# A change to a kernel

A Trainium2 kernel in raw Bass. Each change is traced through the code before it is run; then its result is given, and at the end why.

## The inputs

From the reference program:

~~~python
kernel_name = 'mk_adaln_ffn_d1_seqx_r4_8b305b'
~~~

The reference program's inputs, by name, type and shape:

~~~text
x: float32 [128, 64, 1024]
cond_128: float32 [128, 128]
L0_cond_W0: float32 [128, 128]
L0_cond_b0: float32 [128]
L0_cond_W1: float32 [128, 128]
L0_cond_b1: float32 [128]
L0_cond_W2: float32 [128, 8]
L0_cond_b2: float32 [8]
L0_cond_weight: float32 [8, 64, 64, 1]
L0_cond_bias_k: float32 [8, 64]
L0_ffn_base_W: float32 [1024, 1024]
L0_ffn_router_W: float32 [8, 1024]
L0_ffn_lora_A: float32 [8, 1024, 16]
L0_ffn_lora_B: float32 [8, 16, 1024]
~~~

## The kernel

This version passes the check below. Parts that the changes do not touch are left out, as marked.

~~~python
# ... lines 1 to 7 stand in the diff
    P = 128
    PAR = P // C
    NT = B // PAR
    NP = NT // 2
    K = bias_k.shape[0]
    E, R, _ = lora_b.shape
    ER = E * R
    SD = ER + E
    BANK = 512
    HALF = 4
    WP = 2
    NC = D // P
    CP = C // 2
    SCALING = 32 / 16
    TOP = 2
    B11, B21, T3, T1, T2, T4, B22 = range(7)
    BLOCK = HALF * BANK
    SIDE0 = 7 * BLOCK
    WCOLS = SIDE0 + NC * SD
    LEAD = SD
    HEAD = BANK - LEAD
    A11, A12, S3, S2, S1, A22, S4 = range(7)
    x_t = x.rearrange("(t b) c d -> t (b c) d", b=PAR)
# ... lines 31 to 37 stand in the diff
            return ctx.enter_context(nc.semaphore(name))
        top = [16512]
        def place(name, cols, dt=f32, parts=P):
            at = top[0]
            top[0] += -(-cols * 4 // 32) * 32
            return at, nc.alloc_sbuf_tensor_at(name, [parts, cols], dt, offset=at)
        def over(name, cols, at, dt=f32, parts=P):
            return nc.alloc_sbuf_tensor_at(name, [parts, cols], dt, offset=at)
        w_hi_at, w_hi = place("w_hi", WCOLS, f32r)
        w_lo_at, w_lo = place("w_lo", WCOLS, f32r)
        _, lb_hi = place("lb_hi", D, f32r)
        lb_lo_at, lb_lo = place("lb_lo", D, f32r)
        x_sb = [place(f"x_sb{m}", D)[1] for m in range(2)]
        ya_at, ya = place("ya", 4 * BANK)
        s1_at, s1 = place("s1", BANK)
        s2_at, s2 = place("s2", BANK)
        op_at, op_hi, op_lo = [], [], []
        for n, o in enumerate(("a11", "a12", "s3", "s2", "s1", "a22", "s4")):
            at, hi = place(f"{o}_hi", BANK, f32r)
            op_at.append(at)
            op_hi.append(hi)
            op_lo.append(place(f"{o}_lo", BANK, f32r)[1])
        out_at, out_sb = [], []
        for k in range(2):
            pair = [place(f"out_sb{k}{s}", D) for s in range(2)]
            out_at.append(pair[0][0])
            out_sb.append([t for _, t in pair])
        p1_at, p1 = place("p1", BANK + SD)
        u2_at, u2 = place("u2", BANK)
        mix_w = [place(f"mix_w{m}", P)[1] for m in range(2)]
        bias_sb = [place(f"bias_sb{m}", P)[1] for m in range(2)]
        _, ident = place("ident", P)
        side_b_at, side_b = place("side_b", SD)
        mid_at, mid = place("mid", ER)
        _, mid_hi = place("mid_hi", P, f32r)
        _, mid_lo = place("mid_lo", P, f32r)
        _, logits = place("logits", E)
        _, neg_max = place("neg_max", 1)
        _, beats2 = place("beats", 2 * E * E)
        _, ties2 = place("ties", E * E)
        _, earlier2 = place("earlier", E * E)
        _, rank = place("rank", E)
        _, chosen = place("chosen", E)
        _, exps = place("exps", E)
        _, picked = place("picked", E)
        _, total = place("total", 1)
# ... lines 84 to 89 stand in the diff
        earlier = earlier2[:, :].rearrange("p (a b) -> p a b", a=E)
        w_raw = over("w_raw", WCOLS, w_lo_at)
        lb_raw = over("lb_raw", D, lb_lo_at)
        a_raw = over("a_raw", BLOCK, op_at[S2])
# ... lines 94 to 125 stand in the diff
        BASE = slice(LEAD, LEAD + BANK)
# ... lines 127 to 134 stand in the diff
        att_tr, att_t_ready, bias_mm, bias_ready, bias_out = (sem(n) for n in (
            "att_tr", "att_t_ready", "bias_mm", "bias_ready", "bias_out"))
        att_bc_mm, scaled_set, summed_set, bias_bc_mm, bias_set = (sem(n) for n in (
            "att_bc_mm", "scaled_set", "summed_set", "bias_bc_mm", "bias_set"))
        mix_set = [sem(f"mix_set{m}") for m in range(2)]
        w_hi_set = [sem(f"w_hi_set{n}") for n in range(7)]
        w_lo_set = [sem(f"w_lo_set{n}") for n in range(7)]
# ... lines 142 to 151 stand in the diff
        p1_mm, p2_mm, p7_mm, p6_mm, p5_mm, p4_mm, p3_mm = (sem(f"p{n}_mm") for n in (1, 2, 7, 6, 5, 4, 3))
        op_mm = {A11: p1_mm, A12: p2_mm, S3: p7_mm, S2: p6_mm, S1: p5_mm, A22: p4_mm, S4: p3_mm}
        op_hi_set = [sem(f"op_hi_set{n}") for n in range(7)]
        op_lo_set = [sem(f"op_lo_set{n}") for n in range(7)]
        s3_set, s2_set, s1_set, s4_set = sem("s3_set"), sem("s2_set"), sem("s1_set"), sem("s4_set")
        p1_kept, u2_ready = sem("p1_kept"), sem("u2_ready")
        u2_in22, u2_in12, u2_in21 = sem("u2_in22"), sem("u2_in12"), sem("u2_in21")
        route_step, exps_ready, side_b_kept = sem("route_step"), sem("exps_ready"), sem("side_b_kept")
        mid_tr, mid_hi_ready, mid_lo_ready = sem("mid_tr"), sem("mid_hi_ready"), sem("mid_lo_ready")
        up11_mm, up12_mm, up21_mm, up22_mm = (sem(f"up{n}_mm") for n in (11, 12, 21, 22))
        out11_p12, out11_up, out12_done = sem("out11_p12"), sem("out11_up"), sem("out12_done")
# ... lines 163 to 169 stand in the diff
            return isinstance(p, int) and p == NP - 1
        def over_pairs(eng, body):
            for p in range(2):
                body(p, p)
            with eng.Fori(1, NP // 2 - 1) as i:
                for k in range(2):
                    body(i * 2 + k, k)
            for p in range(NP - 2, NP):
                body(p, p % 2)
        def w_piece(blk, n):
            at = blk * BLOCK + n * BLOCK // WP
            return slice(None), slice(at, at + BLOCK // WP)
        def half_block(n):
            return slice(None), slice(n * BLOCK // WP, (n + 1) * BLOCK // WP)
        def y_block(h, s):
            at = (2 * h + s) * BANK
            return ya[:, at:at + BANK]
        OPERAND = {A11: y_block(0, 0), A12: y_block(1, 0), S3: y_block(0, 1), A22: y_block(1, 1),
                   S2: s2[:, :], S1: s1[:, :], S4: y_block(1, 0)}
        W_SIDE = (slice(None), slice(SIDE0, WCOLS))
        block = ctx.enter_context(nc.Block())
# ... lines 191 to 205 stand in the diff
            sp.dma_start(lb_raw[:, :], lora_b.rearrange("e r d -> (e r) d")).then_inc(lb_in, 16)
# ... lines 207 to 228 stand in the diff
                    if not (isinstance(p, int) and p < 2):
                        sp.wait_ge(out_stored[k][s], 8 * (p - k))
# ... lines 231 to 247 stand in the diff
                    if not last(p):
                        load_residual(p + 1, 1 - k)
                if not (isinstance(p, int) and p >= NP - 2):
                    for m in range(2):
                        load_x(p + 2, m)
            def store(p, k):
                sp.wait_ge(out11_up, p + 1)
                sp.wait_ge(out12_done, p + 1)
                sp.dma_start(out_rows[p, 0, :, :], out_sb[k][0][:, :]).then_inc(out_stored[k][0], 16)
                sp.wait_ge(out21_up, p + 1)
                sp.wait_ge(out22_up, p + 1)
                sp.dma_start(out_rows[p, 1, :, :], out_sb[k][1][:, :]).then_inc(out_stored[k][1], 16)
            over_pairs(sp, body)
            store(NP - 1, 1)
            for k in range(2):
                for s in range(2):
                    sp.wait_ge(out_stored[k][s], 16 * (NP // 2))
        @block.gpsimd
        def _(pool):
            nc.gpsimd.memset(ident[:, :], 0.0).then_inc(zeros_set, 1)
            nc.gpsimd.memset(earlier, 1.0).then_inc(zeros_set, 1)
            pool.wait_ge(zeros_set, 2)
            nc.gpsimd.affine_select(out=ident[:, :], in_=ident[:, :], compare_op=ALU.not_equal, fill=1.0,
# ... lines 271 to 273 left out
            for m in range(2):
                nc.gpsimd.memset(mix_w[m][:, :], 0.0).then_inc(zeros_set, 1)
# ... lines 276 to 291 left out
            def make_t4(n):
                pool.wait_ge(b_in, 16)
                pool.wait_ge(t2_made, n + 1)
                nc.gpsimd.tensor_tensor(w_raw[w_piece(T4, n)], b_raw[half_block(n)], w_raw[w_piece(T2, n)],
# ... lines 296 to 299 left out
            def sum_s2(n):
                pool.wait_ge(y_ready, 4 * n + 4)
                pool.wait_ge(s3_set, n + 1)
                if not first(n):
                    pool.wait_ge(op_lo_set[S2], n)
                nc.gpsimd.tensor_tensor(s2[:, :], y_block(0, 1), y_block(1, 1), ALU.add).then_inc(s2_set, 1)
            def sums_s1_s4(n):
                pool.wait_ge(s2_set, n + 1)
                if not first(n):
                    pool.wait_ge(op_lo_set[S1], n)
# ... lines 310 to 319 stand in the diff
            make_t4(1)
            sums_s1_s4(0)
            pool.wait_ge(lb_hi_set, 1)
            nc.gpsimd.tensor_tensor(lb_lo[:, :], lb_raw[:, :], lb_hi[:, :].bitcast(f32),
                                    ALU.subtract).then_inc(lb_lo_set, 1)
            def add_u2(p, k):
                pool.wait_ge(u2_ready, p + 1)
                pool.wait_ge(out22_p7, p + 1)
                for s, half, done in ((1, 1, u2_in22), (0, 1, u2_in12), (1, 0, u2_in21)):
                    pool.wait_ge(res_in[k][s], 8 * (p - k) + 16)
                    o = out_sb[k][s][:, half * BANK:(half + 1) * BANK]
                    nc.gpsimd.tensor_tensor(o, o, u2[:, :], ALU.add).then_inc(done, 1)
            def body(p, k):
# ... lines 333 to 358 stand in the diff
            pe.wait_ge(mlp_act, 1)
            nc.tensor.matmul(mlp_ps[0][:, 0:P], w1_sb, h1[:, :], start=True, stop=True).then_inc(mlp_mm, 1)
# ... lines 361 to 367 stand in the diff
                nc.tensor.matmul(att_bc[:, m * K:(m + 1) * K], pick_half[:, m * P:(m + 1) * P], att_n[:, :],
                                 start=True, stop=True).then_inc(att_bc_mm, 1)
            nc.tensor.transpose(mlp_ps[0][0:K, 0:B], att_n[:, :], ident[:, :]).then_inc(att_tr, 1)
# ... lines 371 to 391 stand in the diff
                mm = nc.tensor.matmul(y_ps[q % 2][:, j * P:(j + 1) * P], x_sb[m][:, c * P:(c + 1) * P],
                                      mix_w[m][:, :], start=True, stop=True)
                if j == HALF - 1:
                    mm.then_inc(mixed, 1)
# ... lines 396 to 404 stand in the diff
                pe.wait_ge(op_hi_set[o], p + 1)
                pe.wait_ge(op_lo_set[o], p + 1)
            def wait_block(p, blk, j):
                if first(p) and j % (HALF // WP) == 0:
                    pe.wait_ge(w_lo_set[blk], j // (HALF // WP) + 1)
            def product(o, blk, to, j, begin):
                at = blk * BLOCK + j * BANK
                for n, (y, w) in enumerate(SPLITS):
                    mm = nc.tensor.matmul(to[:, 0:BANK], y[o][:, j * P:(j + 1) * P], w[:, at:at + BANK],
# ... lines 414 to 416 left out
            def product_with_side(o, blk, to, j, half, begin):
                at = blk * BLOCK + j * BANK
                side = SIDE0 + (half * HALF + j) * SD
                for n, (y, w) in enumerate(SPLITS):
                    start, stop = (begin and j == 0 and n == 0), (j == HALF - 1 and n == 2)
                    nc.tensor.matmul(to[:, LEAD:BANK], y[o][:, j * P:(j + 1) * P], w[:, at:at + HEAD],
                                     start=start, stop=stop, skip_group_check=True)
                    tail = bass.AP(w[:, :].tensor, at + HEAD, [[WCOLS, P], [side - at - HEAD, 2], [1, SD]])
                    mm = nc.tensor.matmul(to[:, BANK:BANK + 2 * SD].rearrange("p (a n) -> p a n", a=2),
# ... lines 426 to 428 left out
            def transpose_mid(t):
                pe.wait_ge(route_step, ROUTE * t + ROUTE)
                nc.tensor.transpose(pd[:, 0:P], mid[:, :], ident[:, :]).then_inc(mid_tr, 1)
# ... lines 432 to 434 left out
            def up(half, to, begin, done):
                cols = slice(half * BANK, (half + 1) * BANK)
                for n, (m, w) in enumerate(((mid_hi, lb_hi), (mid_hi, lb_lo), (mid_lo, lb_hi))):
# ... lines 438 to 440 left out
            def body(p, k):
                def mixed_in(place, j):
                    q = place - 3 * first(p)
                    if not last(p) and 0 <= q < 4:
                        mix_chunk(p + 1, q, j)
                wait_operand(A11, p)
                if not first(p):
                    pe.wait_ge(out11_p12, p)
                    pe.wait_ge(route_step, 2 * ROUTE * p - ROUTE)
                for j in range(HALF):
                    wait_block(p, B11, j)
                    mm = product_with_side(A11, B11, pa, j, 0, True)
# ... lines 453 to 455 left out
                    if j == 1 and not first(p):
                        pe.wait_ge(out11_up, p)
                        transpose_mid(2 * p - 1)
                if not first(p):
                    wait_mid(2 * p - 1)
# ... lines 461 to 469 stand in the diff
                    wait_block(p, B21, j)
                    mm = product_with_side(A12, B21, pa, j, 1, False)
                    if j == HALF - 1:
                        mm.then_inc(p2_mm, 1)
# ... lines 474 to 480 stand in the diff
                for j in range(HALF):
                    wait_block(p, T3, j)
                    mm = product_with_side(S3, T3, pb, j, 0, True)
                    if j == HALF - 1:
# ... lines 485 to 487 left out
                if not first(p):
                    pe.wait_ge(out21_up, p)
                for j in range(HALF):
                    wait_block(p, T2, j)
                    mm = product(S2, T2, pd, j, True)
# ... lines 493 to 496 left out
                if not first(p):
                    pe.wait_ge(out22_up, p)
                for j in range(HALF):
                    wait_block(p, T1, j)
                    mm = product(S1, T1, pc, j, True)
# ... lines 502 to 509 left out
                for j in range(HALF):
                    wait_block(p, T4, j)
                    mm = product_with_side(A22, T4, pb, j, 1, False)
# ... lines 513 to 515 left out
                if first(p):
                    pe.wait_ge(lb_lo_set, 1)
                wait_mid(2 * p)
                up(0, pd, True, up11_mm)
                wait_operand(S4, p)
                pe.wait_ge(out22_p5, p + 1)
                for j in range(HALF):
                    wait_block(p, B22, j)
                    mm = product(S4, B22, pc, j, False)
# ... lines 525 to 527 left out
                up(1, pc, False, up12_mm)
            over_pairs(pe, body)
            pe.wait_ge(out11_up, NP)
            transpose_mid(2 * NP - 1)
            wait_mid(2 * NP - 1)
            up(0, pd, True, up21_mm)
            pe.wait_ge(out12_done, NP)
            up(1, pc, True, up22_mm)
        @block.scalar
        def _(act):
            nc.scalar.activation(warm[:, :], nc.const_aps.tensor(0.0, (P, 1)), ACT.Gelu)
# ... lines 539 to 550 stand in the diff
                    nc.scalar.copy(dst[:, :, b, :], summed[m][rows, :].rearrange("i (s c) -> i s c", s=2)
                                   ).then_inc(mix_set[m], 1)
            act.wait_ge(params_in, 16)
            act.wait_ge(mlp_mm, 1)
            nc.scalar.activation(h1[:, :], mlp_ps[1][:, 0:P], ACT.Gelu, bias=b0_sb).then_inc(mlp_act, 1)
            act.wait_ge(mlp_mm, 2)
            nc.scalar.activation(h2[:, :], mlp_ps[0][:, 0:P], ACT.Gelu, bias=b1_sb).then_inc(mlp_act, 1)
            nc.scalar.activation(warm[:, :], nc.const_aps.tensor(0.0, (P, 1)), ACT.Exp)
            act.wait_ge(att_step, 2)
            nc.scalar.activation(exps[:, :], att[:, :], ACT.Exp, bias=att_nm[:, :],
                                 accum_out=att_sum[:, :]).then_inc(att_exp, 1)
            act.wait_ge(att_tr, 1)
            nc.scalar.copy(att_t[:, :], mlp_ps[0][0:K, 0:B]).then_inc(att_t_ready, 1)
            act.wait_ge(bias_mm, 1)
            nc.scalar.copy(bias_rows[:, :], bias_ps).then_inc(bias_ready, 1)
# ... lines 566 to 580 stand in the diff
                act.wait_ge(set_by, count)
                if not first(p):
                    act.wait_ge(op_mm[o], p)
                nc.scalar.activation(op_hi[o][:, :], OPERAND[o], ACT.Copy).then_inc(op_hi_set[o], 1)
# ... lines 585 to 587 left out
            def split_mid(t, up_done, count):
                act.wait_ge(mid_tr, t + 1)
                if up_done is not None:
                    act.wait_ge(up_done, count)
                nc.scalar.activation(mid_hi[:, :], pd[:, 0:P], ACT.Copy).then_inc(mid_hi_ready, 1)
            def keep_p1(p):
                act.wait_ge(p1_mm, p + 1)
                if not first(p):
                    act.wait_ge(u2_ready, p)
# ... lines 597 to 604 stand in the diff
                keep_p1(0)
                act.wait_ge(b_in, 16)
                for n in range(WP):
                    take_hi(B21, n)
# ... lines 609 to 619 stand in the diff
                act.wait_ge(t1_made, WP)
                for n in range(WP):
                    act.wait_ge(t2_made, n + 1)
                    take_hi(T2, n)
# ... lines 624 to 632 stand in the diff
                split_mid(0, None, 0)
                for n in range(WP):
                    take_hi(B22, n)
# ... lines 636 to 643 stand in the diff
                split_high(S2, p, s2_set, p + 1)
                split_high(S1, p, s1_set, p + 1)
                split_mid(2 * p - 1, up12_mm, p)
                keep_p1(p)
                split_high(A22, p, y_ready, 4 * p + 4)
                split_high(S4, p, s4_set, p + 1)
                exponents(2 * p)
                if not last(p):
                    split_high(A11, p + 1, y_ready, 4 * p + 6)
                    split_high(S3, p + 1, s3_set, p + 2)
# ... lines 654 to 660 stand in the diff
        def _(dve):
            def take_lo(blk, n):
                dve.wait_ge(w_hi_set[blk], n + 1)
# ... lines 664 to 692 stand in the diff
            dve.wait_ge(bias_set, 2)
            def add_bias(n, q):
# ... lines 695 to 700 stand in the diff
                if h == 1 and not first(n):
                    dve.wait_ge(op_lo_set[A22], n)
                    dve.wait_ge(op_lo_set[S4], n)
                to = ya[:, 2 * h * BANK:2 * (h + 1) * BANK].rearrange("p (s j m r) -> p j s m r", s=2, j=HALF, m=2)
                nc.vector.tensor_tensor(to[:, :, :, m, :],
                                        y_ps[q % 2][:, :].rearrange("p (j s r) -> p j s r", j=HALF, s=2),
                                        bias_sb[m][:, :].rearrange("p (s r) -> p s r", s=2).unsqueeze(1).broadcast_to(
                                            [P, HALF, 2, C]),
                                        ALU.add).then_inc(y_ready, 1)
# ... lines 710 to 713 left out
            def route_logits(t, log):
                nc.vector.tensor_copy(logits[:, :], log).then_inc(route_step, 1)
                dve.wait_ge(route_step, ROUTE * t + 1)
                nc.vector.tensor_reduce(neg_max[:, :], logits[:, :], AX.X, ALU.max, negate=True).then_inc(route_step, 1)
            def route_choice(t):
                other = logits[:, :].unsqueeze(1).broadcast_to([P, E, E])
                own = logits[:, :].unsqueeze(2).broadcast_to([P, E, E])
# ... lines 721 to 723 left out
                nc.vector.tensor_tensor(beats[:, :, E:2 * E], ties, earlier, ALU.mult).then_inc(route_step, 1)
                dve.wait_ge(route_step, ROUTE * t + 5)
                nc.vector.tensor_reduce(rank[:, :], beats, AX.X, ALU.add).then_inc(route_step, 1)
                dve.wait_ge(route_step, ROUTE * t + 6)
                nc.vector.tensor_scalar(chosen[:, :], rank[:, :], float(TOP), None, ALU.is_lt).then_inc(route_step, 1)
            def route_weigh(t, raw):
                dve.wait_ge(route_step, ROUTE * t + 7)
                dve.wait_ge(exps_ready, t + 1)
                nc.vector.tensor_tensor(picked[:, :], exps[:, :], chosen[:, :], ALU.mult).then_inc(route_step, 1)
                dve.wait_ge(route_step, ROUTE * t + 8)
                nc.vector.tensor_reduce(total[:, :], picked[:, :], AX.X, ALU.add).then_inc(route_step, 1)
# ... lines 735 to 737 left out
                nc.vector.tensor_scalar(gate[:, :], picked[:, :], inv_total[:, :], SCALING,
                                        ALU.mult, ALU.mult).then_inc(route_step, 1)
                dve.wait_ge(route_step, ROUTE * t + 11)
                if not first(t):
                    dve.wait_ge(mid_tr, t)
                nc.vector.tensor_tensor(mid[:, :].rearrange("p (e r) -> p e r", e=E),
                                        raw.rearrange("p (e r) -> p e r", e=E),
                                        gate[:, :].unsqueeze(2).broadcast_to([P, E, R]),
                                        ALU.mult).then_inc(route_step, 1)
            def split_mid(t):
                dve.wait_ge(mid_hi_ready, t + 1)
                nc.vector.tensor_tensor(mid_lo[:, :], pd[:, 0:P], mid_hi[:, :].bitcast(f32),
                                        ALU.subtract).then_inc(mid_lo_ready, 1)
            def add_into(k, s, half, src, done):
                o = out_sb[k][s][:, half * BANK:(half + 1) * BANK]
                nc.vector.tensor_tensor(o, src, o, ALU.add).then_inc(done, 1)
# ... lines 754 to 757 left out
            add_bias(0, 3)
            dve.wait_ge(c_in, 16)
            dve.wait_ge(d_in, 16)
            for n in range(WP):
# ... lines 762 to 767 stand in the diff
                dve.wait_ge(u2_in12, p + 1)
                add_into(k, 0, 1, pc[:, :], out12_done)
            def finish_odd(p, k):
                dve.wait_ge(up21_mm, p + 1)
                dve.wait_ge(out21_p74, p + 1)
                add_into(k, 1, 0, pd[:, :], out21_up)
                dve.wait_ge(up22_mm, p + 1)
                dve.wait_ge(out22_p5, p + 1)
                add_into(k, 1, 1, pc[:, :], out22_up)
            def add_side_b(p):
                dve.wait_ge(p4_mm, p + 1)
                nc.vector.tensor_tensor(side_b[:, :], pb[:, SALL], p1[:, BANK:], ALU.add).then_inc(side_b_kept, 1)
# ... lines 780 to 783 left out
            def add_p7(p, k):
                dve.wait_ge(p7_mm, p + 1)
                dve.wait_ge(res_in[k][1], 8 * (p - k) + 16)
                add_into(k, 1, 1, pb[:, BASE], out22_p7)
            def make_u2(p):
                dve.wait_ge(p6_mm, p + 1)
                dve.wait_ge(p1_kept, p + 1)
                if not first(p):
                    dve.wait_ge(u2_in21, p)
                nc.vector.tensor_tensor(u2[:, :], pd[:, :], p1[:, 0:BANK], ALU.add).then_inc(u2_ready, 1)
            def add_p12(p, k):
                dve.wait_ge(res_in[k][0], 8 * (p - k) + 16)
                add_into(k, 0, 0, pa[:, BASE], out11_p12)
            def add_p5(p, k):
                dve.wait_ge(p5_mm, p + 1)
                dve.wait_ge(u2_in22, p + 1)
                add_into(k, 1, 1, pc[:, :], out22_p5)
            def add_up11_p74(p, k):
                dve.wait_ge(up11_mm, p + 1)
                dve.wait_ge(out11_p12, p + 1)
                add_into(k, 0, 0, pd[:, :], out11_up)
                dve.wait_ge(u2_in21, p + 1)
                add_into(k, 1, 0, pb[:, BASE], out21_p74)
            def first_body():
                for n in range(WP):
                    take_lo(B21, n)
# ... lines 810 to 815 stand in the diff
                dve.wait_ge(p2_mm, 1)
                route_logits(0, pa[:, SLOG])
                route_choice(0)
                route_weigh(0, pa[:, SMID])
# ... lines 820 to 827 left out
                for n in range(WP):
                    take_lo(T4, n)
# ... lines 830 to 833 left out
                split_low(S4, 0)
                add_bias(1, 1)
                split_low(A11, 1)
# ... lines 837 to 847 stand in the diff
                mixing = not last(p)
                finish_out12(p - 1, 1 - k)
                split_low(S2, p)
# ... lines 851 to 858 left out
                route_logits(2 * p, pa[:, SLOG])
# ... lines 860 to 862 left out
                route_weigh(2 * p, pa[:, SMID])
# ... lines 864 to 871 left out
                    add_bias(p + 1, 3)
                add_p12(p, k)
                split_mid(2 * p)
# ... lines 875 to 882 stand in the diff
            finish_odd(NP - 1, 1)
    return nc
def lay_out(np, x, cond_128, L0_cond_W0, L0_cond_b0, L0_cond_W1, L0_cond_b1, L0_cond_W2, L0_cond_b2, L0_cond_weight,
            L0_cond_bias_k, L0_ffn_base_W, L0_ffn_router_W, L0_ffn_lora_A, L0_ffn_lora_B):
    P = 128
# ... lines 888 to 899 stand in the diff
    import numpy as np
    import concourse.bacc as bacc
    from concourse.bass_utils import run_bass_kernel_spmd
    nc = bacc.Bacc("TRN2", target_bir_lowering=False, num_devices=1)
    arrays, args = {}, []
    for name, laid in lay_out(np, **{n: np.asarray(a) for n, a in inputs.items()}).items():
        a = np.ascontiguousarray(laid)
        arrays[f"in_{name}"] = a
        args.append(nc.dram_tensor(f"in_{name}", a.shape, mybir.dt.from_np(a.dtype), kind="ExternalInput").ap())
    shape = inputs['x'].shape
    args.append(nc.dram_tensor("out", shape, mybir.dt.float32, kind="ExternalOutput").ap())
    adaln_ffn_kernel(nc, *args)
    r = run_bass_kernel_spmd(nc, [arrays], core_ids=[0])
    return r.results[0]["out"]
~~~

## The check

Each version is built for the chip and then run in the instruction-level simulator with its race detector on. The run must end, and the outputs must be finite and agree with the reference within bounds. A version can fail by a data race, a semaphore race, a deadlock, NaN or inf, wrong values, a read of memory that it has not written, or a refusal by the build. The simulator fills memory that was never written with NaN and refuses most reads of bytes that still belong to an earlier tile.

## Change 1, to the kernel above

~~~diff
--- before.py
+++ after.py
@@ -1,7 +1,7 @@
 import concourse.bass as bass
 from concourse import mybir
 from contextlib import ExitStack
-def adaln_ffn_kernel(nc, x, params, b2, mix_t, mix_rows, bias_k, base_t, side, lora_b, out):
+def adaln_ffn_kernel(nc, x, params, mix_t, bias_k, base_t, side, lora_b, out):
     f32, f32r = mybir.dt.float32, mybir.dt.float32r
     ALU, ACT, AX = mybir.AluOpType, mybir.ActivationFunctionType, mybir.AxisListType
     B, C, D = x.shape
@@ -31,7 +31,6 @@
     x_rows = x.rearrange("(p b) (c s) d -> p s (b c) d", b=2 * PAR, s=2)
     out_rows = out.rearrange("(p b) (c s) d -> p s (b c) d", b=2 * PAR, s=2)
     bias_dram = nc.dram_tensor("bias_rows", [2, B * CP], f32)
-    agg_dram = nc.dram_tensor("agg_rows", [B, C * C], f32)
     ctx = ExitStack()
     with ctx:
         def sem(name):
@@ -84,6 +83,9 @@
         _, inv_total = place("inv_total", 1)
         _, gate = place("gate", E)
         _, warm = place("warm", 1)
+        _, mix_i = place("mix_i", C * K)
+        _, att_rows = place("att_rows", NT * K)
+        summed = [place(f"summed{m}", C)[1] for m in range(2)]
         assert top[0] <= 229344
         beats = beats2[:, :].rearrange("p (a b) -> p a b", a=E)
         ties = ties2[:, :].rearrange("p (a b) -> p a b", a=E)
@@ -94,32 +96,32 @@
         b_raw = over("b_raw", BLOCK, op_at[A22])
         c_raw = over("c_raw", BLOCK, w_hi_at + T2 * BLOCK * 4)
         d_raw = w_raw[:, B22 * BLOCK:(B22 + 1) * BLOCK]
-        agg = over("agg", C * C, w_hi_at + T4 * BLOCK * 4)
-        mix_k = over("mix_k", C * C, out_at[0], parts=K)
         mlp_at = op_at[A12]
         PCOLS = params.shape[1]
         mlp = over("mlp", PCOLS, mlp_at)
         cond_t, w0_sb, w1_sb = (mlp[:, n * P:(n + 1) * P] for n in range(3))
         w2_sb = mlp[:, 3 * P:3 * P + K]
         b0_sb, b1_sb = (mlp[:, 3 * P + K + n:3 * P + K + n + 1] for n in range(2))
+        b2_sb = mlp[:, 3 * P + K + 2:3 * P + 2 * K + 2]
         h1, h2 = (over(f"h{n}", P, mlp_at + (3 + n) * P * 4 + 256) for n in range(2))
-        mix_i = over("mix_i", C * K, p1_at)
-        scaled = [over(f"scaled{m}", C * K, at) for m, at in enumerate((u2_at, s1_at))]
-        summed = [over(f"summed{m}", C, side_b_at + m * C * 4) for m in range(2)]
+        scaled = over("scaled", C * K, u2_at)
         pick_row = over("pick_row", 2 * PAR * P, ya_at)
         pick_half = over("pick_half", 2 * PAR * C, ya_at + 2 * PAR * P * 4)
+        hot = over("hot", BANK, ya_at + 2 * PAR * (P + C) * 4, f32r)
+        parity = over("parity", P, s2_at)
+        parity2 = over("parity2", PAR, s2_at + P * 4)
+        own_tile = over("own_tile", NT, s2_at + 2 * P * 4)
+        att_spread = over("att_spread", NT * K, s1_at)
         att_t = over("att_t", B, mid_at, parts=K)
         bk_sb = over("bk_sb", C, mid_at + 512, parts=K)
         bias_rows = over("bias_rows_sb", C, mid_at + 768)
-        att, b2_sb, att_n, att_nm, att_sum = (over(f"att{n}", c, mid_at + 1024 + n * 32) for n, c in enumerate(
-            (K, K, K, 1, 1)))
+        att, att_n, att_nm, att_sum = (over(f"att{n}", c, mid_at + 1024 + n * 32) for n, c in enumerate(
+            (K, K, 1, 1)))
         pa = ctx.enter_context(nc.psum_tensor("pa", [P, 2 * BANK], f32))
         pb = ctx.enter_context(nc.psum_tensor("pb", [P, 2 * BANK], f32))
         pc = ctx.enter_context(nc.psum_tensor("pc", [P, BANK], f32))
         pd = ctx.enter_context(nc.psum_tensor("pd", [P, BANK], f32))
         y_ps = [ctx.enter_context(nc.psum_tensor(f"y_ps{h}", [P, BANK], f32)) for h in range(2)]
-        agg_ps = [pa[:, 0:BANK], pa[:, BANK:], pb[:, 0:BANK], pb[:, BANK:], pc[:, :], pd[:, :], pb[:, 0:BANK],
-                  pb[:, BANK:]]
         mlp_ps = y_ps
         att_bc = pc[:, 0:2 * K]
         bias_ps, bias_bc = pd[:, 0:C], pd[:, C:C + 2 * PAR * C]
@@ -127,8 +129,8 @@
         SMID = slice(LEAD + BANK, LEAD + BANK + ER)
         SLOG = slice(LEAD + BANK + ER, LEAD + BANK + SD)
         SALL = slice(LEAD + BANK, LEAD + BANK + SD)
-        params_in, b2_in, mix_i_in, mix_k_in, bk_in, side_in, lb_in = (sem(n) for n in (
-            "params_in", "b2_in", "mix_i_in", "mix_k_in", "bk_in", "side_in", "lb_in"))
+        params_in, mix_i_in, bk_in, side_in, lb_in = (sem(n) for n in (
+            "params_in", "mix_i_in", "bk_in", "side_in", "lb_in"))
         a_in, b_in, c_in, d_in = (sem(n) for n in ("a_in", "b_in", "c_in", "d_in"))
         zeros_set, consts_set, pick_set = sem("zeros_set"), sem("consts_set"), sem("pick_set")
         mlp_mm, mlp_act, att_step, att_exp = sem("mlp_mm"), sem("mlp_act"), sem("att_step"), sem("att_exp")
@@ -142,10 +144,10 @@
         t1_made, t2_made, t3_made, t4_made = (sem(f"t{n}_made") for n in (1, 2, 3, 4))
         side_hi_set, side_lo_set, lb_hi_set, lb_lo_set = (sem(n) for n in (
             "side_hi_set", "side_lo_set", "lb_hi_set", "lb_lo_set"))
-        agg_mm, agg_act, agg_out = sem("agg_mm"), sem("agg_act"), sem("agg_out")
+        spread_set, att_rows_mm, att_rows_set = sem("spread_set"), sem("att_rows_mm"), sem("att_rows_set")
+        hot_set = sem("hot_set")
         x_in = [sem(f"x_in{m}") for m in range(2)]
-        mix_w_in = [sem(f"mix_w_in{m}") for m in range(2)]
-        MIX_W = 16 * (PAR + 1)
+        bias_in = [sem(f"bias_in{m}") for m in range(2)]
         res_in = [[sem(f"res_in{k}{s}") for s in range(2)] for k in range(2)]
         out_stored = [[sem(f"out_stored{k}{s}") for s in range(2)] for k in range(2)]
         mixed, y_ready = sem("mixed"), sem("y_ready")
@@ -163,7 +165,6 @@
         out21_p74, out21_up = sem("out21_p74"), sem("out21_up")
         out22_p7, out22_p5, out22_up = sem("out22_p7"), sem("out22_p5"), sem("out22_up")
         ROUTE = 12
-        NA = C * C // BANK
         def first(p):
             return isinstance(p, int) and p == 0
         def last(p):
@@ -191,15 +192,12 @@
         @block.sync
         def _(sp):
             sp.dma_start(mlp[:, :], params).then_inc(params_in, 16)
-            sp.dma_start(b2_sb[:, :], b2.partition_broadcast(P)).then_inc(b2_in, 16)
+            sp.dma_start(mix_i[:, :], mix_t).then_inc(mix_i_in, 16)
+            sp.dma_start(bk_sb[:, :], bias_k).then_inc(bk_in, 16)
             sp.dma_start(a_raw[:, :], base_t[0, :, :]).then_inc(a_in, 16)
-            for b in range(PAR):
-                sp.dma_start(mix_i[b * C:(b + 1) * C, :], mix_t).then_inc(mix_i_in, 16)
-            sp.dma_start(bk_sb[:, :], bias_k).then_inc(bk_in, 16)
-            for m in range(2):
-                sp.dma_start(x_sb[m][:, :], x_t[m, :, :]).then_inc(x_in[m], 16)
-            sp.dma_start(mix_k[:, :], mix_rows).then_inc(mix_k_in, 16)
+            sp.dma_start(x_sb[0][:, :], x_t[0, :, :]).then_inc(x_in[0], 16)
             sp.dma_start(w_raw[W_SIDE], side).then_inc(side_in, 16)
+            sp.dma_start(x_sb[1][:, :], x_t[1, :, :]).then_inc(x_in[1], 16)
             sp.dma_start(c_raw[:, :], base_t[1, :, :]).then_inc(c_in, 16)
             sp.dma_start(d_raw, base_t[3, :, :]).then_inc(d_in, 16)
             sp.dma_start(b_raw[:, :], base_t[2, :, :]).then_inc(b_in, 16)
@@ -207,22 +205,12 @@
             def mixing_bias(t, m):
                 sp.dma_start(bias_sb[m][:, :].rearrange("p (s r) -> p s r", s=2),
                              bias_dram.rearrange("s (t r) -> t s r", t=NT)[t, :, :].partition_broadcast(P)
-                             ).then_inc(mix_w_in[m], 16)
-            def mixing_weights(t, m, rows):
-                for b in range(PAR):
-                    dst = mix_w[m][b * C:(b + 1) * C, :].rearrange("i (s b c) -> i s b c", s=2, b=PAR)
-                    r = PAR * t + b
-                    if rows is agg:
-                        src = agg[r:r + 1, :].rearrange("b (i s c) -> b i s c", i=C, s=2)
-                    else:
-                        src = agg_dram[r, :].rearrange("(i s c) -> i s c", i=C, s=2)
-                    sp.dma_start(dst[:, :, b, :], src).then_inc(mix_w_in[m], 16)
+                             ).then_inc(bias_in[m], 16)
             def next_x(n, m):
                 sp.wait_ge(y_ready, 4 * n + m - 1)
                 sp.dma_start(x_sb[m][:, :], x_t[2 * n + m, :, :]).then_inc(x_in[m], 16)
             def load_x(n, m):
                 next_x(n, m)
-                mixing_weights(2 * n + m, m, agg_dram)
                 mixing_bias(2 * n + m, m)
             def load_residual(p, k):
                 for s in range(2):
@@ -231,17 +219,11 @@
                     sp.dma_start(out_sb[k][s][:, :], x_rows[p, s, :, :]).then_inc(res_in[k][s], 16)
             for m in range(2):
                 next_x(1, m)
-            sp.wait_ge(agg_mm, NA)
             load_residual(0, 0)
-            sp.wait_ge(agg_act, NA)
-            for m in range(2):
-                mixing_weights(2 + m, m, agg)
             sp.wait_ge(bias_out, 16)
             for m in range(2):
                 mixing_bias(2 + m, m)
-            sp.dma_start(agg_dram.ap(), agg[:, :]).then_inc(agg_out, 16)
             load_residual(1, 1)
-            sp.wait_ge(agg_out, 16)
             def body(p, k):
                 if not first(p):
                     store(p - 1, 1 - k)
@@ -310,10 +292,20 @@
                 nc.gpsimd.tensor_tensor(s1[:, :], s2[:, :], y_block(0, 0), ALU.add).then_inc(s1_set, 1)
                 pool.wait_ge(op_lo_set[A12], n + 1)
                 nc.gpsimd.tensor_tensor(y_block(1, 0), y_block(1, 0), s2[:, :], ALU.subtract).then_inc(s4_set, 1)
+            def scale_mix(n, m):
+                if first(n - 1 if isinstance(n, int) else n):
+                    pool.wait_ge(att_rows_set, 1)
+                pool.wait_ge(summed_set, 2 * n + m)
+                nc.gpsimd.tensor_tensor(scaled[:, :].rearrange("p (c k) -> p c k", k=K),
+                                        mix_i[:, :].rearrange("p (c k) -> p c k", k=K),
+                                        att_rows[:, bass.ts(2 * n + m, K)].unsqueeze(1).broadcast_to(
+                                            [P, C, K]), ALU.mult).then_inc(scaled_set, 1)
             make_t1(0)
             sums(0)
             make_t1(1)
+            scale_mix(1, 0)
             make_t2(0)
+            scale_mix(1, 1)
             make_t2(1)
             sum_s2(0)
             make_t4(0)
@@ -333,26 +325,25 @@
                 if not last(p):
                     sums(p + 1)
                 add_u2(p, k)
+                mixes = not (isinstance(p, int) and p >= NP - 2)
+                if mixes:
+                    pool.wait_ge(u2_in21, p + 1)
+                    scale_mix(p + 2, 0)
                 if not last(p):
                     sum_s2(p + 1)
+                if mixes:
+                    scale_mix(p + 2, 1)
+                if not last(p):
                     sums_s1_s4(p + 1)
             over_pairs(pool, body)
         @block.tensor
         def _(pe):
             def keep_warm(times):
                 for _ in range(times):
-                    nc.tensor.transpose(pb[:, 0:P], ident[:, :], ident[:, :])
-            def mixing_kernels(n):
-                if n == 4:
-                    pe.wait_ge(scaled_set, 2)
-                elif n == 5:
-                    pe.wait_ge(bias_set, 2)
-                elif n >= 6:
-                    pe.wait_ge(agg_act, n - 3)
-                nc.tensor.matmul(agg_ps[n], att_t[:, :], mix_k[:, n * BANK:(n + 1) * BANK],
-                                 start=True, stop=True).then_inc(agg_mm, 1)
+                    nc.tensor.matmul(pb[:, 0:BANK], hot[:, 0:P], hot[:, :], start=True, stop=True)
+            pe.wait_ge(hot_set, 1)
             pe.wait_ge(consts_set, 1)
-            keep_warm(3)
+            keep_warm(2)
             pe.wait_ge(params_in, 16)
             nc.tensor.matmul(mlp_ps[1][:, 0:P], w0_sb, cond_t, start=True, stop=True).then_inc(mlp_mm, 1)
             keep_warm(1)
@@ -361,7 +352,7 @@
             keep_warm(1)
             pe.wait_ge(mlp_act, 2)
             nc.tensor.matmul(mlp_ps[1][:, 0:K], h2[:, :], w2_sb, start=True, stop=True).then_inc(mlp_mm, 1)
-            keep_warm(4)
+            keep_warm(3)
             pe.wait_ge(att_step, 4)
             pe.wait_ge(pick_set, 2)
             for m in range(2):
@@ -371,21 +362,18 @@
             pe.wait_ge(bk_in, 16)
             pe.wait_ge(att_t_ready, 1)
             nc.tensor.matmul(bias_ps, att_t[:, :], bk_sb[:, :], start=True, stop=True).then_inc(bias_mm, 1)
-            pe.wait_ge(mix_k_in, 16)
-            mixing_kernels(0)
+            keep_warm(1)
             pe.wait_ge(bias_ready, 1)
             for b in range(2 * PAR):
                 mm = nc.tensor.matmul(bias_bc[:, b * C:(b + 1) * C], pick_row[:, b * P:(b + 1) * P], bias_rows[:, :],
                                       start=True, stop=True)
             mm.then_inc(bias_bc_mm, 1)
+            keep_warm(2)
             def mix_chunk(n, q, j):
                 m, h = q % 2, q // 2
                 if h == 0 and j == 0:
                     pe.wait_ge(x_in[m], 16 * n + 16)
-                    if first(n):
-                        pe.wait_ge(mix_set[m], 2)
-                    else:
-                        pe.wait_ge(mix_w_in[m], MIX_W * n)
+                    pe.wait_ge(mix_set[m], PAR * n + PAR)
                 if j == 0 and not (first(n) and h == 0):
                     pe.wait_ge(y_ready, 4 * n + q - 1)
                 c = h * HALF + j
@@ -396,9 +384,10 @@
             for q in range(4):
                 for j in range(HALF):
                     mix_chunk(0, q, j)
-                if q < 3:
-                    mixing_kernels(q + 1)
-            pe.wait_ge(agg_act, 2)
+                if q == 1:
+                    pe.wait_ge(spread_set, 1)
+                    nc.tensor.matmul(pb[:, BANK:], parity[:, :], att_spread[:, :], start=True,
+                                     stop=True).then_inc(att_rows_mm, 1)
             pe.wait_ge(side_lo_set, 1)
             SPLITS = ((op_hi, w_hi), (op_hi, w_lo), (op_lo, w_hi))
             def wait_operand(o, p):
@@ -461,9 +450,6 @@
                     up(0, pd, True, up21_mm)
                     pe.wait_ge(out12_done, p)
                     up(1, pc, True, up22_mm)
-                else:
-                    for n in range(4, NA):
-                        mixing_kernels(n)
                 wait_operand(A12, p)
                 pe.wait_ge(p1_kept, p + 1)
                 for j in range(HALF):
@@ -474,7 +460,7 @@
                     mixed_in(1, j)
                 wait_operand(S3, p)
                 if first(p):
-                    pe.wait_ge(agg_act, NA)
+                    pe.wait_ge(att_rows_set, 1)
                 else:
                     pe.wait_ge(out21_p74, p)
                     pe.wait_ge(side_b_kept, p)
@@ -539,12 +525,12 @@
             def take_hi(blk, n):
                 nc.scalar.activation(w_hi[w_piece(blk, n)], b_raw[half_block(n)] if blk == B21 else
                                      w_raw[w_piece(blk, n)], ACT.Copy).then_inc(w_hi_set[blk], 1)
-            def take_agg(n):
-                act.wait_ge(agg_mm, n + 1)
-                nc.scalar.copy(agg[:, n * BANK:(n + 1) * BANK], agg_ps[n]).then_inc(agg_act, 1)
-            def place_mix(m):
-                act.wait_ge(zeros_set, 4)
-                act.wait_ge(summed_set, m + 1)
+            def place_mix(n, m):
+                act.wait_ge(summed_set, 2 * n + m + 1)
+                if first(n):
+                    act.wait_ge(zeros_set, 4)
+                else:
+                    act.wait_ge(mixed, 4 * n + m - 1)
                 for b in range(PAR):
                     rows = slice(b * C, (b + 1) * C)
                     dst = mix_w[m][rows, :].rearrange("i (s b c) -> i s b c", s=2, b=PAR)
@@ -566,15 +552,13 @@
             act.wait_ge(bias_ready, 1)
             act.dma_start(bias_dram.rearrange("s (b c) -> b s c", b=B),
                           bias_rows[:, :].rearrange("b (s c) -> b s c", s=2)).then_inc(bias_out, 16)
-            place_mix(0)
+            place_mix(0, 0)
             act.wait_ge(bias_bc_mm, 1)
             for m in range(2):
                 nc.scalar.copy(bias_sb[m][:, :].rearrange("p (s b c) -> p b s c", s=2, b=PAR),
                                bias_bc[:, m * P:(m + 1) * P].rearrange("p (b s c) -> p b s c", s=2, b=PAR)
                                ).then_inc(bias_set, 1)
-            take_agg(0)
-            place_mix(1)
-            take_agg(1)
+            place_mix(0, 1)
             act.wait_ge(side_in, 16)
             nc.scalar.activation(w_hi[W_SIDE], w_raw[W_SIDE], ACT.Copy).then_inc(side_hi_set, 1)
             def split_high(o, p, set_by, count):
@@ -597,8 +581,8 @@
                     act.wait_ge(side_b_kept, p)
                 nc.scalar.activation(p1[:, :], pa[:, LEAD:LEAD + BANK + SD], ACT.Copy).then_inc(p1_kept, 1)
             split_high(A11, 0, y_ready, 2)
-            take_agg(2)
-            take_agg(3)
+            act.wait_ge(att_rows_mm, 1)
+            nc.scalar.copy(att_rows[:, :], pb[:, BANK:]).then_inc(att_rows_set, 1)
             split_high(A12, 0, y_ready, 4)
             split_high(S3, 0, s3_set, 1)
             def first_body():
@@ -609,11 +593,11 @@
                 for n in range(WP):
                     act.wait_ge(t3_made, n + 1)
                     take_hi(T3, n)
-                for n in range(4, NA):
-                    take_agg(n)
+                place_mix(1, 0)
                 for n in range(WP):
                     act.wait_ge(t1_made, n + 1)
                     take_hi(T1, n)
+                place_mix(1, 1)
                 act.wait_ge(lb_in, 16)
                 nc.scalar.activation(lb_hi[:, :], lb_raw[:, :], ACT.Copy).then_inc(lb_hi_set, 1)
                 exponents(0)
@@ -624,9 +608,6 @@
                 split_high(S2, 0, s2_set, 1)
                 split_high(S1, 0, s1_set, 1)
                 split_high(A22, 0, y_ready, 4)
-                act.wait_ge(agg_out, 16)
-                act.wait_ge(mix_w_in[0], MIX_W)
-                act.wait_ge(mix_w_in[1], MIX_W)
                 for n in range(WP):
                     act.wait_ge(t4_made, n + 1)
                     take_hi(T4, n)
@@ -636,8 +617,10 @@
                 split_high(S4, 0, s4_set, 1)
                 split_high(A11, 1, y_ready, 6)
                 split_high(S3, 1, s3_set, 2)
+                place_mix(2, 0)
                 exponents(1)
                 split_high(A12, 1, y_ready, 8)
+                place_mix(2, 1)
             def body(p, k):
                 if first(p):
                     return first_body()
@@ -654,7 +637,12 @@
                 split_mid(2 * p, up22_mm, p)
                 if not last(p):
                     split_high(A12, p + 1, y_ready, 4 * p + 8)
+                mixes = not (isinstance(p, int) and p >= NP - 2)
+                if mixes:
+                    place_mix(p + 2, 0)
                 exponents(2 * p + 1)
+                if mixes:
+                    place_mix(p + 2, 1)
             over_pairs(act, body)
             split_mid(2 * NP - 1, up12_mm, NP)
         @block.vector
@@ -664,29 +652,49 @@
                 nc.vector.tensor_tensor(w_lo[w_piece(blk, n)], b_raw[half_block(n)] if blk == B21 else
                                         w_raw[w_piece(blk, n)], w_hi[w_piece(blk, n)].bitcast(f32),
                                         ALU.subtract).then_inc(w_lo_set[blk], 1)
+            def sum_mix(n, m):
+                dve.wait_ge(scaled_set, 2 * n + m + 1)
+                if not first(n):
+                    dve.wait_ge(mix_set[m], PAR * n)
+                nc.vector.tensor_reduce(summed[m][:, :], scaled[:, :].rearrange("p (c k) -> p c k", k=K), AX.X,
+                                        ALU.add).then_inc(summed_set, 1)
             dve.wait_ge(consts_set, 1)
+            nc.vector.tensor_copy(hot[:, :].rearrange("j (b p) -> j b p", b=2 * PAR),
+                                  ident[:, 0:2 * PAR].unsqueeze(2).broadcast_to([P, 2 * PAR, P])).then_inc(hot_set, 1)
             for table, wide in ((pick_half, C), (pick_row, P)):
                 nc.vector.tensor_copy(table[:, :].rearrange("j (b p) -> j b p", b=2 * PAR),
                                       ident[:, 0:2 * PAR].unsqueeze(2).broadcast_to([P, 2 * PAR, wide])
                                       ).then_inc(pick_set, 1)
+            by_tile = ident[:, :].rearrange("j (t b) -> j t b", b=PAR)
+            nc.vector.tensor_reduce(parity2[:, :], by_tile.rearrange("j t b -> j b t"), AX.X, ALU.add
+                                    ).then_inc(pick_set, 1)
+            nc.vector.tensor_reduce(own_tile[:, :], by_tile, AX.X, ALU.add).then_inc(pick_set, 1)
+            dve.wait_ge(pick_set, 3)
+            nc.vector.tensor_copy(parity[:, :].rearrange("j (b i) -> j b i", b=PAR),
+                                  parity2[:, :].unsqueeze(2).broadcast_to([P, PAR, C])).then_inc(pick_set, 1)
             dve.wait_ge(mlp_mm, 3)
-            dve.wait_ge(b2_in, 16)
-            nc.vector.tensor_tensor(att[:, :], mlp_ps[1][:, 0:K], b2_sb[:, :], ALU.add).then_inc(att_step, 1)
+            dve.wait_ge(params_in, 16)
+            nc.vector.tensor_tensor(att[:, :], mlp_ps[1][:, 0:K], b2_sb, ALU.add).then_inc(att_step, 1)
             dve.wait_ge(att_step, 1)
             nc.vector.tensor_reduce(att_nm[:, :], att[:, :], AX.X, ALU.max, negate=True).then_inc(att_step, 1)
             dve.wait_ge(att_exp, 1)
             nc.vector.reciprocal(att_sum[:, :], att_sum[:, :]).then_inc(att_step, 1)
             dve.wait_ge(att_step, 3)
             nc.vector.tensor_scalar(att_n[:, :], exps[:, :], att_sum[:, :], None, ALU.mult).then_inc(att_step, 1)
-            dve.wait_ge(mix_i_in, 16 * PAR)
+            dve.wait_ge(mix_i_in, 16)
             dve.wait_ge(att_bc_mm, 2)
             for m in range(2):
-                by_kernel = scaled[m][:, :].rearrange("p (c k) -> p c k", k=K)
-                nc.vector.tensor_tensor(by_kernel, mix_i[:, :].rearrange("p (c k) -> p c k", k=K),
+                if m:
+                    dve.wait_ge(summed_set, m)
+                nc.vector.tensor_tensor(scaled[:, :].rearrange("p (c k) -> p c k", k=K),
+                                        mix_i[:, :].rearrange("p (c k) -> p c k", k=K),
                                         att_bc[:, m * K:(m + 1) * K].unsqueeze(1).broadcast_to([P, C, K]),
                                         ALU.mult).then_inc(scaled_set, 1)
-                dve.wait_ge(scaled_set, m + 1)
-                nc.vector.tensor_reduce(summed[m][:, :], by_kernel, AX.X, ALU.add).then_inc(summed_set, 1)
+                sum_mix(0, m)
+            dve.wait_ge(pick_set, 5)
+            nc.vector.tensor_tensor(att_spread[:, :].rearrange("j (t k) -> j t k", k=K),
+                                    own_tile[:, :].unsqueeze(2).broadcast_to([P, NT, K]),
+                                    att_n[:, :].unsqueeze(1).broadcast_to([P, NT, K]), ALU.mult).then_inc(spread_set, 1)
             dve.wait_ge(side_hi_set, 1)
             nc.vector.tensor_tensor(w_lo[W_SIDE], w_raw[W_SIDE], w_hi[W_SIDE].bitcast(f32),
                                     ALU.subtract).then_inc(side_lo_set, 1)
@@ -695,6 +703,7 @@
                 m, h = q % 2, q // 2
                 dve.wait_ge(mixed, 4 * n + q + 1)
                 if h == 0 and not first(n):
+                    dve.wait_ge(bias_in[m], 16 * n)
                     dve.wait_ge(s1_set, n)
                     dve.wait_ge(op_lo_set[S3], n)
                     dve.wait_ge(op_lo_set[A11], n)
@@ -762,6 +771,7 @@
                 nc.vector.tensor_tensor(w_raw[w_piece(T3, n)], c_raw[half_block(n)], w_raw[w_piece(B22, n)],
                                         ALU.subtract).then_inc(t3_made, 1)
             split_low(A12, 0)
+            sum_mix(1, 0)
             split_low(S3, 0)
             def finish_out12(p, k):
                 dve.wait_ge(up12_mm, p + 1)
@@ -810,6 +820,7 @@
                 dve.wait_ge(t3_made, WP)
                 for n in range(WP):
                     take_lo(T3, n)
+                sum_mix(1, 1)
                 dve.wait_ge(t2_made, WP)
                 for n in range(WP):
                     take_lo(T1, n)
@@ -837,11 +848,13 @@
                 add_p12(0, 0)
                 add_p5(0, 0)
                 add_bias(1, 2)
+                sum_mix(2, 0)
                 split_low(S3, 1)
                 add_side_b(0)
                 add_bias(1, 3)
                 add_up11_p74(0, 0)
                 split_low(A12, 1)
+                sum_mix(2, 1)
             def body(p, k):
                 if first(p):
                     return first_body()
@@ -875,8 +888,13 @@
                 if mixing:
                     split_low(A12, p + 1)
                 add_p5(p, k)
+                mixes = not (isinstance(p, int) and p >= NP - 2)
+                if mixes:
+                    sum_mix(p + 2, 0)
                 add_side_b(p)
                 add_up11_p74(p, k)
+                if mixes:
+                    sum_mix(p + 2, 1)
             over_pairs(dve, body)
             finish_out12(NP - 1, 1)
             split_mid(2 * NP - 1)
@@ -888,12 +906,11 @@
     K, C = L0_cond_bias_k.shape
     D = L0_ffn_base_W.shape[0]
     params = np.concatenate([cond_128.T, L0_cond_W0, L0_cond_W1, L0_cond_W2, L0_cond_b0[:, None],
-                             L0_cond_b1[:, None]], axis=1)
+                             L0_cond_b1[:, None], np.broadcast_to(L0_cond_b2, (P, K))], axis=1)
     mix = L0_cond_weight.reshape(K, C // 2, 2, C)
     base_t = L0_ffn_base_W.T.reshape(2, D // 2 // P, P, 2, D // 2).transpose(0, 3, 2, 1, 4).reshape(4, P, -1)
     columns = np.concatenate([L0_ffn_lora_A.transpose(1, 0, 2).reshape(D, -1), L0_ffn_router_W.T], axis=1)
-    return dict(x=x, params=params, b2=L0_cond_b2, mix_t=mix.transpose(3, 2, 1, 0).reshape(C, -1),
-                mix_rows=mix.transpose(0, 3, 2, 1).reshape(K, -1),
+    return dict(x=x, params=params, mix_t=np.tile(mix.transpose(3, 2, 1, 0).reshape(C, -1), (P // C, 1)),
                 bias_k=L0_cond_bias_k.reshape(K, C // 2, 2).transpose(0, 2, 1).reshape(K, C), base_t=base_t,
                 side=columns.reshape(D // P, P, -1).transpose(1, 0, 2).reshape(P, -1), lora_b=L0_ffn_lora_B)
 def kernel(**inputs):
~~~

### Trace

1. Hunks in diff order.
- Signature: `b2` and `mix_rows` go; `agg_dram` goes.
- New placed buffers: `mix_i`, `att_rows`, `summed`.
- Overlays: `agg`, `mix_k` and the second `scaled` go. `scaled` sits on `u2`, `hot` on `ya`, `parity`/`parity2`/`own_tile` on `s2`, `att_spread` on `s1`, `b2_sb` inside `mlp`.
- Semaphores: `agg_*`, `mix_w_in`, `b2_in` and `mix_k_in` go; `spread_set`, `att_rows_mm`, `att_rows_set`, `hot_set`, `bias_in` arrive.
- Sync queue: weight DMAs go; bias DMAs stay on `bias_in`.
- Pool: `scale_mix`. PE: `hot` warmups, no `mixing_kernels`, one parity matmul into `pb[:, BANK:]`.
- ACT: `place_mix(n, m)` every pair, the `att_rows` copy, `take_agg` and three waits removed. DVE: tables, `sum_mix`, `bias_in` wait.
- Host: `b2` joins `params`, `mix_t` is tiled.

2. Shapes. `mix_set` formerly counted 2 per tile, so PAR=2 and C=64. With B=128, NT=64 and NP=32. The copy of `pb[:, BANK:]` (512 columns) into `att_rows` (NT*K) gives K=8. BLOCK=2048 with four quadrants gives D=1024. ER=128 fits the 128-partition transpose, and R=16 with E=8 fits the scaling, so SD=136 and WCOLS=15424.

3. Does SBUF still fit? Base 16512; w pair 123392 → 139904; lb pair 8192 → 148096; x 8192 → 156288; ya 8192 → 164480; s1, s2 4096 → 168576; operands 28672 → 197248; out 16384 → 213632; p1 2592 → 216224; u2 2048 → 218272; mix_w and bias_sb 2048 → 220320; ident 512, side_b 544, mid 512, mid_hi/lo 1024 → 222912; logits and neg_max 64; beats, ties, earlier 1024 → 224000; five small 160 and three small 96 → 224256. New: 2048+2048+512 → 228864. The assert allows 229344; 480 bytes remain.

4. Overlay extents. `params` is 3*128+8+2+8=402 columns, 1608 bytes; `h1` starts at 1792. `hot` covers bytes 3072 to 5120 of `ya` (8192). `own_tile` ends at 1280 of `s2`. `scaled` is 2048 on `u2`. No extents collide.

5. Values of `att_rows`. `parity[j,(b,i)]` is 1 where j%2=b; `att_spread[j,(t,k)]` is `att_n[j,k]` where j is in tile t. The contraction over j leaves `att_n[2t+b,k]`. `bass.ts(2 * n + m, K)` picks tile 2n+m, and broadcasting over C multiplies `mix_i` with k innermost. The tiled `mix_t` matches the former PAR separate loads. Values agree.

6. Who wrote the tables before PE reads? `parity` follows `pick_set` 3, and `att_spread` waits `pick_set` 5, so all five table writes are done. PE waits `spread_set` 1, posted by DVE after that. `hot` is written to an f32r tile before `hot_set`. Pool overwrites `s2` only after `y_ready` 4, which follows `mixed` 4, issued on PE after the parity matmul; matmuls complete in program order on TensorE, as the Trainium skill's tensor engine page states. The `ya` writer waits `mixed` 1, later than all reads of `hot`.

7. PSUM after the removed waits. `mixing_kernels(4)` carried `scaled_set` 2 (pc) and `(5)` carried `bias_set` 2 (pd). Is pc or pd now overwritten early? DVE executes its scale operations, then `dve.wait_ge(bias_set, 2)`, then `add_bias(0, 0)`; PE waits `y_ready` 1 at q=2, before any product. Both orders survive. `pb` bank 1 is read by ACT, and S3 at p=0 keeps `pe.wait_ge(att_rows_set, 1)`. Warmups use bank 0 only. `pa` has no early reader now.

8. `scaled` against `u2`. First trips: DVE writes m=0, sums, waits `summed_set` 1, writes m=1, sums; Pool n=1 waits `summed_set` 2 and 3. For p=0, Pool waits `u2_in21` 1 after its own three reads, then waits `summed_set` 4 and 5. The next `make_u2(1)` is in DVE body 1, behind `split_low(S2, 1)`, whose wait on `op_hi_set[S2]` follows ACT's `place_mix(2, 1)` and so `summed_set` 6, which `sum_mix(2, 1)` posts. Middle p: `scale_mix(p+2,0)` waits 2p+4, and DVE waits `scaled_set` 2p+5. Last: p=29 makes n=31; p=30 and 31 skip it. The counts of `scaled_set` (2 from DVE, the rest Pool) are ordered by `summed_set`.

9. `mix_w` reuse. `place_mix(n, m)` waits `mixed` 4n+m-1: for n=1 that is 3 and 4, the second-half chunks of pair 0. PE waits `mix_set[m]` 2n+2. `sum_mix` waits `mix_set[m]` 2n before replacing `summed[m]`. Zeros outside the blocks persist. These hold for n=31 also.

10. Deadlock, pair 0. DVE `sum_mix(2,0)` needs Pool `scale_mix(2,0)`, after `add_u2(0)`; DVE has already run `add_p12` and `add_p5`. ACT `place_mix(2,0)` precedes `exponents(1)`, but `sum_mix(2,0)` precedes `add_side_b(0)`, so no loop. `scale_mix(2,1)` follows `sum_s2(1)`, which needs `y_ready` 8 from `add_bias(1,3)`, ahead of `sum_mix(2,1)`. In setup, `scale_mix(1,1)` needs `sum_mix(1,0)`, right behind `split_low(A12,0)`. In a middle body, `sum_mix(p+2,0)` stands before `add_side_b(p)` and `place_mix(p+2,0)` before `exponents(2p+1)`; the same order. No cycle among printed lines.

11. Bias. DMA for n=1 waits `y_ready` 3 and 4, after `add_bias(0,2)` and `(0,3)`, the last readers, and `bias_out`. DVE waits `bias_in[m]` 16n at h=0. One DMA per slot semaphore is outstanding, so 16n means landed.

12. Removed ACT waits: `agg_out` and `mix_w_in`. They protected `agg` in T4's `w_hi`, now absent. They also implied `bias_out`: `bias_rows` lies at `mid_at + 768`, inside `mid_hi`, and a DMA reads it. Does `split_mid(0, None, 0)` still follow that read? ACT waits `mid_tr` 1 there. The remaining chain is `bias_out` → `bias_in` → `add_bias(1,0)` on DVE → whatever PE waits on before `transpose_mid(0)`. The place of `add_bias(1,0)` and that transpose are in left-out lines. The DMA is issued long before, but the printed lines neither establish nor break the order.

13. `mix_k` gone frees `out_sb[0]`, so `load_residual(0, 0)` no longer needs `agg_mm`. Its other ordering is untouched.

14. Weighing: counts, space, PSUM handovers and values hold. The riskiest new access is the Pool write of `scaled` over `u2`, closed by `pool.wait_ge(u2_in21, p + 1)` and `summed_set`. The residual doubt is the `bias_rows` read under `mid_hi`, which would be a data race if unordered. The forecast is a pass.

Verdict before the run: it passes the check (chance of passing: 68 in 100).

### Result

The version failed with a data race.

~~~text
RaceCondition: Single-core race (core 0)
WRITE(mid_hi_85) without proper synchronization with prior op READ(bias_rows_sb_122) that updates bias_out to 16, but this WRITE only waited on bias_out >= 0. The prior op is SDMA packets on HWDGE queue of Activation (qActDynamicHW) engines 0,1,2,3,4,5,6,7,8,9,10,11,12,13,14,15 (#0 on engine 0).
Prior Instruction I-1921 : ACT DMACopy wait:S[bias_ready]>=1 out=[dt.float32@bias_rows_set:[[32, 128], [4096, 2], [1, 32]]] in=[dt.float32@bias_rows_sb_122_set:[[64, 128], [32, 2], [1, 32]]] queue=qActDynamicHW mode=Copy oob_is_err=True cce_op=AluOpType.bypass single_packet=False ant_dge_precooked=True  update:S[bias_out]+=16
Current Instruction I-1984 : ACT Activation wait:S[mid_tr]>=1 out=[dt.float32r@mid_hi_85_set:[[128, 128], [1, 128]]] in=[dt.float32@pd_set:[[512, 128], [1, 128]], 0, 1, 0] func=ActivationFunctionType.Copy  update:S[mid_hi_ready]++1
~~~

## Trying a fix

Step 12 found this. Prior I-1921 is the ACT DMA reading `bias_rows_sb_122` and raising `bias_out` to 16; current I-1984 is `split_mid(0, None, 0)` writing `mid_hi_85` after only `mid_tr` 1. ACT needs `bias_out` 16 directly before that first write.

~~~diff
--- before.py
+++ after.py
@@ -612,4 +612,5 @@
                     act.wait_ge(t4_made, n + 1)
                     take_hi(T4, n)
+                act.wait_ge(bias_out, 16)
                 split_mid(0, None, 0)
                 for n in range(WP):
~~~

The full 16 means that the DMA has finished reading, and every later write of `mid_hi` follows on ACT. The DMA depends only on `bias_ready`, so the wait adds no cycle, count or space. The other old tenants of this region are read by compute engines whose semaphores still order them. The remaining risk is a second race among the new `scaled` and `summed` handovers, hidden by this first stop. Chance of passing: 88 in 100.

The patched version passed the check.

The pass confirms that `act.wait_ge(bias_out, 16)` closes the reported race and brings no deadlock, and the check reports no second fault behind it; the patched version was not run on a chip. The patch cures the fault and takes back no part of the change. It gives up only the overlap of the bias read with ACT's work from `split_mid(0, None, 0)` on. The wait could also stand where the deleted waits stood, before the T4 loop on ACT; it would order the same read before the same write.

## Why change 1 failed

Before the change, `act.wait_ge(mix_w_in[0], MIX_W)` protected the read: its count included a `mixing_bias` DMA that SP issued after `sp.wait_ge(bias_out, 16)`. The waits on `mix_w_in[1]` and `agg_out` carried the same order, since SP issued a DMA that each of them counts after that wait. By the Trainium skill's DMA page, only the full completion increment shows that a DMA has finished; issue order on the ACT queue does not. On a chip the hazard is unguarded, but the DMA is issued much earlier and probably finishes first.

The trace in hindsight. Step 12 reached the exact place, including the overlap and the lost implication of `bias_out`, then left it open because `add_bias(1, 0)` and the transpose lie in left-out lines. Step 14 forecast a pass although no chain had been found.

Printed lines settle the DVE part. `add_bias(1, 0)` executes `dve.wait_ge(op_lo_set[S3], n)` with n=1, so it must come after `split_low(S3, 0)` on the same queue. From there the printed DVE sequence runs through `first_body` to `route_weigh(0, pa[:, SMID])` with no `add_bias`. The `route_step` count that `transpose_mid(0)` waits for therefore precedes it, and does not carry `bias_out` to ACT.

Another PE wait could: `mix_chunk(1, 2, 0)` waits for `y_ready` 5, which `add_bias(1, 0)` posts. Whether it comes before `transpose_mid(0)` is in left-out lines, so step 12 was right that the printed lines do not decide it. The failed run shows that no such chain orders the write, and the patched version, with a direct wait, passes.

"Issued long before" is a fact about time, not an order. The sums in step 3 and the counts in steps 8, 9 and 11 recount correctly.

To carry over. When a change deletes a wait, list every earlier access, a DMA's read included, whose completion that wait carried directly or indirectly, and for each reused byte find a remaining wait chain that reaches the overwriting engine before its write.
